# A change to a kernel

A Trainium2 kernel in raw Bass. Each change is traced through the code before it is run; then its result is given, and at the end why.

## The inputs

From the reference program:

~~~python
kernel_name = 'mk_xattn_ffn_d1_seqx_r2_4f4bd9'
~~~

The reference program's inputs, by name, type and shape:

~~~text
x: float32 [8, 512, 2048]
ctx_4096: float32 [8, 512, 2048]
L0_ffn_A_w: float32 [512, 2048]
L0_ffn_B_w: float32 [2048, 512]
L0_ffn_Wq_w: float32 [16, 2048]
L0_ffn_keys: float32 [64, 16]
~~~

## The kernel

This version passes the check below. Parts that the changes do not touch are left out, as marked.

~~~python
from contextlib import ExitStack
import numpy as np
import concourse.bass as bass
from concourse import mybir
F32 = mybir.dt.float32
F32R = mybir.dt.float32r
ALU = mybir.AluOpType
ACT = mybir.ActivationFunctionType
B, L, D = 8, 512, 2048
P = 128
CH = 512
GPB = D // CH
# ... lines 13 to 18 left out
NFFN, EXPERTS, RANK, RDIM, TOPE = 512, 64, 8, 16, 16
# ... lines 20 to 22 left out
KD = D // P
KN = NFFN // P
# ... lines 25 to 28 left out
def transform_tables():
# ... lines 30 to 64 left out
    for par in range(2):
        for fn in (cos, sin):
            for half in range(2):
# ... lines 68 to 75 left out
                elif half == 0:
# ... lines 77 to 104 left out
def build_program(nc, x, ctx, a_w, b_w, wq_w, keys, tables, out):
    with ExitStack() as st:
        place = [st]
        def sb(name, shape, dt=F32):
            return place[0].enter_context(nc.sbuf_tensor(name, shape, dt))
# ... lines 110 to 113 left out
            return place[0].enter_context(nc.psum_tensor(name, shape, F32))
        def sem(name):
            return st.enter_context(nc.semaphore(name))
        ident, pace = sb("ident", [P, P]), sb("pace", [P, 32])
        bn_x, norm_x = sb("bn_x", [P, LT, GPB, 6]), [sb(f"norm_x{n}", [P, LT, 2]) for n in range(2)]
        rstd2, shift2 = sb("rstd2", [P, TT]), sb("shift2", [P, TT])
        early = ExitStack()
        place[0] = early
        xfs, v_cyc, v_neg = [None, None], [None, None], [None, None]
        xfs[0], half_fold, stat_in = sb("xf0", [P, 4, CH]), sb("half_fold", [P, 4, CH]), sb("stat_in", [P, LT, CH])
        xfs[1], vf = sb("xf1", [P, 4, CH]), sb("vf", [P, 4, CH])
        fwd, v_last = sb("fwd", [P, 13, P]), sb("v_last", [P, CH])
        v_cyc[0], v_neg[0] = sb("v_cyc0", [P, 6, CH]), sb("v_neg0", [P, 6, CH])
        p_f, lags = sb("p_f", [P, 4, CH]), sb("lags", [P, 2, L])
        e, pick = sb("e", [P, CT, L]), sb("pick", [P, CT, L])
        v_neg[1], v_cyc[1] = sb("v_neg1", [P, 6, CH]), sb("v_cyc1", [P, 6, CH])
        w_hi, w_lo = sb("w_hi", [P, LT, CH], F32R), sb("w_lo", [P, LT, CH], F32R)
        wts_hi, wts_lo = sb("wts_hi", [P, 16, P], F32R), sb("wts_lo", [P, 16, P], F32R)
        prod = sb("prod", [P, 2, 4, CH])
        r_f, back = sb("r_f", [P, 8, CH]), sb("back", [P, 12, P])
        att_sb = sb("att_sb", [P, 4, CH])
        ones, rstd, shift = sb("ones", [P, 2]), sb("rstd", [P, LT]), sb("shift", [P, LT])
        consts = sb("consts", [P, 1 + LT])
        top, exp_top = sb("top", [P, CT, 16]), sb("exp_top", [P, CT, TOPK])
        neg_max, exp_sum, inv_sum = sb("neg_max", [P, CT]), sb("exp_sum", [P, CT]), sb("inv_sum", [P, CT])
        evac_ps = [ps(f"evac{s}", [P, CH]) for s in range(2)]
        lag_ps = [ps(f"lag{s}", [P, L]) for s in range(2)]
        pair_ps = ps("pair", [P, 4, CH])
        early.close()
        place[0] = st
        rows = [sb(f"rows{n}", [P, D]) for n in range(2)]
        xin, cin = sb("xin", [P, D // 2]), sb("cin", [P, D // 2])
# ... lines 146 to 153 stand in the diff
        score_exp, gate = sb("score_exp", [P, EXPERTS]), sb("gate", [P, EXPERTS])
        zg = sb("zg", [P, NFFN])
        zt_hi, zt_lo = sb("zt_hi", [P, KN, P], F32R), sb("zt_lo", [P, KN, P], F32R)
        b_in = under("b_in", [P, 4, KN, 512])
        b_lo, b_hi = sb("b_lo", [P, 4, KN, 512], F32R), sb("b_hi", [P, 4, KN, 512], F32R)
        tp_ps = [ps(f"tp{n}", [P, 4, P]) for n in range(2)]
        z_ps, sc_ps, zt_ps = ps("z", [P, NFFN]), ps("score_sums", [P, 512]), ps("zt", [P, KN, P])
        out_ps = [ps(f"out{n}", [P, 512]) for n in range(2)]
        start_loaded, tables_loaded, fwd_loaded, tables_split = (
            sem("start_loaded"), sem("tables_loaded"), sem("fwd_loaded"), sem("tables_split"))
        stat_loaded, stat_used = sem("stat_loaded"), sem("stat_used")
        norm_step, root_done, norm_ready = sem("norm_step"), sem("root_done"), sem("norm_ready")
        consts_set = sem("consts_set")
        x_loaded = [sem(f"x_loaded{n}") for n in range(2)]
        v_loaded, last_loaded, normed = sem("v_loaded"), sem("last_loaded"), sem("normed")
        x_half, x_ready, v_half, v_ready = sem("x_half"), sem("x_ready"), sem("v_half"), sem("v_ready")
        evac_ready, evac_act, evac_dve, minus_done = sem("evac_ready"), sem("evac_act"), sem("evac_dve"), sem("minus_done")
        dc_ready, dc_put = sem("dc_ready"), sem("dc_put")
        w_hi_done, w_lo_done = sem("w_hi_done"), sem("w_lo_done")
        pair_ready, prod_ready, add_done = sem("pair_ready"), sem("prod_ready"), sem("add_done")
        lag_ready, odd_copied, corr_summed = sem("lag_ready"), sem("odd_copied"), sem("corr_summed")
        topk_step, exp_done, inv_done, picked = sem("topk_step"), sem("exp_done"), sem("inv_done"), sem("picked")
        weighted, w_folded = sem("weighted"), sem("w_folded")
        even_copied, att_done, stored = sem("even_copied"), sem("att_done"), sem("stored")
        rows_loaded = [[sem(f"rows_loaded{n}_{h}") for h in range(2)] for n in range(RING)]
        small_loaded, xin_loaded, out_stored = sem("small_loaded"), sem("xin_loaded"), sem("out_stored")
        cin_loaded, c_added = sem("cin_loaded"), sem("c_added")
        part_loaded = [sem(f"part_loaded{n}") for n in range(PARTS)]
# ... lines 182 to 188 stand in the diff
        z_ready, zg_ready, zt_ready, zt_hi_done, zt_lo_done = (
            sem("z_ready"), sem("zg_ready"), sem("zt_ready"), sem("zt_hi_done"), sem("zt_lo_done"))
        out_ready, out_taken = sem("out_ready"), sem("out_taken")
        x_t = x.rearrange("b (j p) d -> b p j d", p=P)
        ctx_t = ctx.rearrange("b (j p) d -> b p j d", p=P)
        att_t = out.rearrange("b (j p) d -> b p j d", p=P)
        x_halves = x.rearrange("b l d -> (b l) d").rearrange("(h p) d -> h p d", p=P // 2)
        out_quarters, out_eighths = (out.rearrange("b l d -> (b l) d").rearrange("(h p) d -> h p d", p=P // n) for n in (4, 8))
        out_halves = out.rearrange("b l d -> (b l) d").rearrange("(h p) d -> h p d", p=P // 2)
        def at_tile(arr, t, pieces=2):
            return arr[bass.ds(pieces * t, pieces)].rearrange("h p d -> (h p) d")
        def quarter(r, off):
            return (3 + r + off) % GPB, (3 + r + off) // GPB
        def at_group(arr, k, r, off):
            q, later = quarter(r, off)
            return arr[bass.ds(k + later, 1), :, :, q * CH:(q + 1) * CH].rearrange("o p j c -> (o p) j c")
        def turned(l):
            return (evac_ps[0][:], pair_ps[:, 2, :], pair_ps[:, 3, :], evac_ps[1][:])[l]
        def left_in(t):
            return evac_ps[t][:] if t < 2 else lag_ps[t - 2][:]
        def is_step(i, n):
            return isinstance(i, int) and i == n
        def evac_cyc(i, n):
            return n if is_step(i, 0) else 12 * i - 4 + n
        def evac_neg(i, n):
            return 4 + n if is_step(i, 0) else 12 * i + n
        def evac_wt(i, n):
            return 12 * i + 4 + n - (8 if is_step(i, GROUPS) else 0)
        def pair_x(i, n):
            return n if is_step(i, 0) else 8 * i - 6 + n
        def pair_w(i, n):
            return 8 * i - 4 + n - (2 if is_step(i, GROUPS) else 0)
        def pair_out(i, n):
            return 8 * i + n - (2 if is_step(i, GROUPS) else 0)
        def prod_x(i, n):
            return n if is_step(i, 0) else 6 * i - 4 + n
        def prod_w(i, n):
            return 6 * i - 2 + n - (2 if is_step(i, GROUPS) else 0)
# ... lines 227 to 244 left out
        HALVES = (slice(0, D // 2), slice(D // 2, D))
# ... lines 246 to 249 left out
        def tp_at(t, q):
            return 4 * t + q
        def out_at(t, q):
            return 4 * t + q
        def later_tile(u):
            return not (isinstance(u, int) and u + 2 >= TT)
# ... lines 256 to 267 left out
        def _(sp):
# ... lines 269 to 292 left out
            def body(k, r, a, b, f, s):
                i = 4 * k + 3 + r
                if i + 2 < GROUPS:
                    sp.wait_ge(pair_ready, pair_x(i, 1) + 1)
# ... lines 297 to 330 left out
                to = at_tile(out_eighths, u - 1, 8) if h == 0 else at_tile(out_quarters, u - 1, 4)
                sp.dma_start(to[:, HALVES[h]], rows[r][:, HALVES[h]]).then_inc(out_stored, 16)
            def last_group(i):
                sp.wait_ge(stored, 16 * GPB)
                sp.wait_ge(pair_ready, pair_x(i - 1, 1) + 1)
                sp.wait_ge(stat_used, LT * (1 + GPB * (B - 1)))
                for h in range(2):
                    load_rows(0, 0, h)
                load_others(0, 0, 0)
                sp.wait_ge(v_ready, i + 1)
                for h in range(2):
                    load_rows(0, 1, h)
                sp.wait_ge(pair_ready, pair_x(i, 1) + 1)
                load_part(0)
                sp.wait_ge(evac_ready, evac_neg(i, 3) + 1)
                sp.wait_ge(dc_ready, i + 1)
                load_part(1)
                load_part(2)
                load_others(0, 0, 1)
                sp.wait_ge(prod_ready, prod_w(i, 3) + 1)
                sp.wait_ge(dc_put, i)
                load_part(3)
                load_others(0, 1, 0)
            def last_step(i):
                sp.wait_ge(evac_ready, evac_wt(i, 3) + 1)
                for h in range(2):
                    load_rows(0, 2, h)
                load_others(0, 1, 1)
                sp.wait_ge(prod_ready, prod_w(i, 1) + 1)
                for h in range(2):
                    load_rows(0, 3, h)
                sp.wait_ge(pair_ready, pair_w(i, 3) + 1)
# ... lines 363 to 370 stand in the diff
            steps(body)
            def tile_step(u, k, r, a, b, f):
                if later_tile(u) and not (isinstance(u, int) and u < 2):
                    sp.wait_ge(out_stored, 16 * (2 * u - 2))
                    load_rows(k, 3 + r, 1)
                if later_tile(u):
                    load_others(k, 3 + r, 1)
                if later_tile(u + 1):
                    load_others(k, 4 + r, 0)
                if is_step(u, 1):
                    sp.wait_ge(stored, 16 * GROUPS)
                if b:
                    store_half(u, r, 0)
                    if later_tile(u + 1):
                        sp.wait_ge(out_stored, 16 * (2 * u - 1))
                        load_rows(k, 4 + r, 0)
                    store_half(u, r, 1)
            each_tile(sp, tile_step)
            sp.wait_ge(out_stored, 2 * 16 * TT)
        @block.tensor
        def _(pe):
            def split_mm(out, lhs_hi, lhs_lo, rhs_hi, rhs_lo, start, stop):
                nc.tensor.matmul(out, lhs_hi, rhs_hi, start=start, stop=False)
                nc.tensor.matmul(out, lhs_hi, rhs_lo, start=False, stop=False)
                return nc.tensor.matmul(out, lhs_lo, rhs_hi, start=False, stop=stop)
            def turn_tile(t, q):
                if q == 0:
# ... lines 398 to 407 stand in the diff
                def ctx_cyclic():
                    pe.wait_ge(v_ready, i + 1)
                    for n, fold in enumerate((0, 3, 2, 1)):
                        if n < 2:
                            if not is_step(i, 0):
                                pe.wait_ge(picked, CT * (i - 1) + n + 1)
                        else:
                            pe.wait_ge(evac_act, 6 * i + n - 1)
                        nc.tensor.matmul(evac_ps[n % 2][:], fwd[:, n, :], vf[:, fold, :], start=True, stop=True).then_inc(evac_ready, 1)
                def x_spectrum(n):
                    if n == 0:
                        pe.wait_ge(x_ready, i + 1)
                    if is_step(i, 1):
                        pe.wait_ge(prod_ready, prod_x(0, n) + 1)
                    elif not is_step(i, 0):
                        if n == 0:
                            pe.wait_ge(even_copied, i - 1)
                        else:
                            pe.wait_ge(att_done, i - 1)
                    for part, (t, fold) in enumerate(((4, 0), (1, 3)) if n == 0 else ((2, 2), (3, 1))):
                        last = nc.tensor.matmul(pair_ps[:, 2 * n + part, :], fwd[:, t, :], xfs[i % 2][:, fold, :], start=True, stop=True)
                    last.then_inc(pair_ready, 1)
                def ctx_negacyclic():
                    for n in range(4):
                        if n < 3:
                            pe.wait_ge(evac_act, 6 * i + 3 + n)
                        else:
                            pe.wait_ge(evac_dve, 2 * i + 1)
                        t = 5 + 4 * (n // 2) + 2 * (n % 2)
                        first, second = (3, 1) if n % 2 == 0 else (0, 2)
                        nc.tensor.matmul(evac_ps[n % 2][:], fwd[:, t, :], vf[:, first, :], start=True, stop=False)
                        nc.tensor.matmul(evac_ps[n % 2][:], fwd[:, t + 1, :], vf[:, second, :], start=False, stop=True).then_inc(evac_ready, 1)
                def turn_weights():
# ... lines 441 to 443 left out
                    for l in range(LT):
                        if l == 0 and a:
                            pe.wait_ge(evac_act, 6 * i + 6)
                        elif l == 1 and a:
                            pe.wait_ge(prod_ready, prod_x(i, 1) + 1)
                        elif l == 1:
                            pe.wait_ge(att_done, i - 1)
                        elif l == 3 and a:
                            pe.wait_ge(evac_dve, 2 * i + 2)
                        for t in range(CT):
                            last = nc.tensor.transpose(turned(l)[:, t * P:(t + 1) * P], pick[:, t, l * P:(l + 1) * P], ident[:])
                        last.then_inc(evac_ready, 1)
                def corr(tiles):
                    if is_step(i, 0):
                        pe.wait_ge(tables_loaded, 16 * 5)
                    pe.wait_ge(add_done, prod_x(i, 1) + 1)
                    for t in tiles:
                        if t >= 2:
                            pe.wait_ge(corr_summed, corr_at(i, t - 2, 1))
                        elif not is_step(i, 0):
                            pe.wait_ge(picked, CT * (i - 1) + 3 + t)
                        ch = slice(t * P, (t + 1) * P)
                        for part, cols in enumerate((slice(0, L // 2), slice(L // 2, L))):
                            for par in range(2):
                                last = nc.tensor.matmul(lag_ps[t % 2][:, cols], p_f[:, 2 * par + part, ch], lags[:, par, cols],
                                                        start=par == 0, stop=par == 1)
                        last.then_inc(lag_ready, 1)
                def weights_spectrum(n):
                    blk = W_BLOCKS[n]
                    if n >= 2:
                        pe.wait_ge(prod_ready, prod_w(i, n - 2) + 1)
                    elif a:
                        pe.wait_ge(prod_ready, prod_x(i, n) + 1)
                    elif n == 0:
# ... lines 478 to 483 left out
                    for part, first in sorted(enumerate((cos_in, sin_in)), key=lambda pf: pf[1]):
                        if n == 0:
                            pe.wait_ge(w_lo_done, LT * (i - 1) + first + 2)
                        for h in range(2):
                            t = 4 * blk + 2 * part + h
                            last = split_mm(pair_ps[:, 2 * (n % 2) + part, :], wts_hi[:, t, :], wts_lo[:, t, :],
                                            w_hi[:, first + h, :], w_lo[:, first + h, :], h == 0, h == 1)
                    last.then_inc(pair_ready, 1)
                def out_row(bank, n):
                    row = ((5, 7, 0), (4, 6, 1), (5, 7, 2), (4, 6, 3))[bank][n]
                    return nc.tensor.matmul(pair_ps[:, bank, :], back[:, 3 * bank + n, :], r_f[:, row, :], start=n == 0, stop=n == 2)
                if a:
                    ctx_cyclic()
                    x_spectrum(0)
                    x_spectrum(1)
                    ctx_negacyclic()
                if b:
                    turn_weights()
                if a:
                    corr((0, 1))
                if b:
                    for n in range(4):
                        weights_spectrum(n)
                if is_step(i, GROUPS):
                    turn_tile(0, 0)
                    turn_tile(0, 1)
                if a:
                    corr((2, 3))
                if b:
                    pe.wait_ge(prod_ready, prod_w(i, 2) + 1)
                    pe.wait_ge(add_done, prod_w(i, 1) + 1)
                    for bank in (0, 1):
                        out_row(bank, 0)
                        out_row(bank, 1)
                    pe.wait_ge(prod_ready, prod_w(i, 3) + 1)
                    for bank in (2, 3):
                        out_row(bank, 0)
# ... lines 521 to 550 stand in the diff
                    pe.wait_ge(zg_ready, u)
                    for m in range(KN):
# ... lines 553 to 566 stand in the diff
                def out_bank(q):
                    if is_step(u, 1) and q == 0:
                        pe.wait_ge(part_hi, PARTS)
                        pe.wait_ge(part_lo, PARTS)
                    if not (is_step(u, 1) and q < 2):
                        pe.wait_ge(out_taken, out_at(u - 1, q) - 1)
                    for m in range(KN):
                        last = split_mm(out_ps[q % 2][:], zt_hi[:, m, :], zt_lo[:, m, :],
                                        b_hi[:, q, m, :], b_lo[:, q, m, :], m == 0, m == KN - 1)
                    last.then_inc(out_ready, 1)
                if f:
                    turn_tile(u + 1, 0)
                    turn_tile(u + 1, 1)
                if b:
                    pe.wait_ge(zt_hi_done, u)
                    pe.wait_ge(zt_lo_done, u)
# ... lines 583 to 592 stand in the diff
            each_tile(pe, tile_step)
        @block.vector
        def _(dve):
            held = [0]
            def hold(sem_, value):
                dve.wait_ge(sem_, value)
                nc.vector.memset(pace[:, held[0] % 32:held[0] % 32 + 1], 0.0)
                held[0] += 1
            def statistics(src, q, n, tiles=range(LT)):
                for j in tiles:
                    op = nc.vector.bn_stats(bn_x[:, j, q, :], src[:, j, :])
                    if n is not None:
                        op.then_inc(stat_used, 1)
            def means(m):
                if not is_step(m, 0):
                    hold(norm_ready, NORM_OPS * m)
                for j in range(LT):
                    nc.vector.bn_aggr(norm_x[0][:, j, :], bn_x[:, j, :, :].rearrange("p g s -> p (g s)")).then_inc(norm_step, 1)
            def invert(m):
                dve.wait_ge(root_done, 3 * m + 3)
                nc.vector.reciprocal(norm_x[1][:, :, 1], norm_x[1][:, :, 1]).then_inc(norm_step, 1)
            dve.wait_ge(start_loaded, 16 * GPB)
            for q, buf in enumerate((e[:], pick[:], p_f[:], r_f[:, 4:8, :])):
                statistics(buf, q, None)
            nc.vector.memset(pace[:], 0.0).then_inc(stat_used, LT)
            hold(stat_used, LT)
            means(0)
            invert(0)
            mean2, root2, near2 = norm_x[0][:, 0, :], norm_x[1][:, 0, 0:1], norm_x[1][:, 0, 1:2]
            bn_x2 = bn_x[:, 0, :, :]
            def part_low(n):
                dve.wait_ge(part_hi, n + 1)
                nc.vector.tensor_tensor(part_of(n, a_lo, b_lo), part_of(n, a_in, b_in), part_of(n, a_hi, b_hi).bitcast(F32),
                                        ALU.subtract).then_inc(part_lo, 1)
# ... lines 627 to 633 stand in the diff
                for q in (2 * h, 2 * h + 1):
                    nc.vector.bn_stats(bn_x2[:, q, :], rows[slot][:, q * 512:(q + 1) * 512]).then_inc(stat2_step, 1)
            def tile_mean(t):
                hold(stat2_step, 9 * t + 4)
                nc.vector.bn_aggr(mean2, bn_x2.rearrange("p g s -> p (g s)")).then_inc(stat2_step, 1)
                dve.wait_ge(stat2_step, 9 * t + 5)
                nc.vector.tensor_scalar(root2, mean2[:, 1:2], EPS, None, ALU.add).then_inc(stat2_step, 1)
            def tile_normalizer(t):
                col = bass.ds(t, 1)
                dve.wait_ge(root2_done, t + 1)
                nc.vector.reciprocal(near2, near2).then_inc(stat2_step, 1)
                dve.wait_ge(stat2_step, 9 * t + 7)
                nc.vector.tensor_tensor(root2, root2, near2, ALU.mult).then_inc(stat2_step, 1)
                dve.wait_ge(stat2_step, 9 * t + 8)
                nc.vector.scalar_tensor_tensor(root2, root2, -0.5, near2, ALU.mult, ALU.mult).then_inc(stat2_step, 1)
                dve.wait_ge(stat2_step, 9 * t + 9)
                nc.vector.scalar_tensor_tensor(rstd2[:, col], root2, 1.5, near2, ALU.add, ALU.mult).then_inc(norm2_ready, 1)
                dve.wait_ge(norm2_ready, 2 * t + 1)
                nc.vector.scalar_tensor_tensor(shift2[:, col], mean2[:, 0:1], -1.0, rstd2[:, col],
                                               ALU.mult, ALU.mult).then_inc(norm2_ready, 1)
            def body(k, r, a, b, f, s):
                i = 4 * k + 3 + r
                cur, before = (r + 1) % 2, r % 2
                def products(idx, pair, vs, plus_one):
                    c_ps, s_ps = (pair_ps[:, 2 * pair + part, :].unsqueeze(1).broadcast_to((P, 2, CH)) for part in range(2))
                    slot = prod[:, pair, :, :]
                    if not (isinstance(idx, int) and idx < 2):
                        dve.wait_ge(add_done, idx - 1)
                    if plus_one:
                        nc.vector.scalar_tensor_tensor(slot[:, 0:2, :], c_ps, 1.0, vs[:, 0:2, :], ALU.add, ALU.mult)
                    else:
                        nc.vector.tensor_tensor(slot[:, 0:2, :], c_ps, vs[:, 0:2, :], ALU.mult)
# ... lines 666 to 685 left out
                def topk(t, stage):
# ... lines 687 to 689 left out
                    elif stage == 1:
                        dve.wait_ge(topk_step, topk_at(i, t, 0))
                        op = nc.vector.tensor_scalar(neg_max[:, t:t + 1], top[:, t, 0:1], -1.0, None, ALU.mult)
                    elif stage == 2:
                        op = nc.vector.match_replace(pick[:, t, :], top[:, t, 0:8], e[:, t, :], NEG)
                    elif stage == 3:
                        hold(topk_step, topk_at(i, t, 2))
                        op = nc.vector.max(top[:, t, 8:16], pick[:, t, :])
                    elif stage == 4:
# ... lines 699 to 724 left out
                if a:
                    for n in range(2):
                        dve.wait_ge(pair_ready, pair_x(i, n) + 1)
# ... lines 728 to 763 left out
                if b:
                    for n in range(4):
                        blk = W_BLOCKS[n]
                        dve.wait_ge(pair_ready, pair_w(i, n) + 1)
# ... lines 768 to 773 left out
                        products(prod_w(i, n), n % 2, vs, blk < 2)
# ... lines 775 to 777 left out
                            tile_normalizer(0)
                if last_step:
                    tile_low(0, 0)
                    tile_low(0, 1)
                    part_low(0)
                    tile_low(0, 2)
                    tile_low(0, 3)
                    part_low(1)
                    part_low(2)
                if a:
                    topk_stages((0, 1), range(6))
                    for t in (0, 1):
                        choose(t)
                    sums_of((2, 3))
                    topk_stages((2, 3), range(4))
                if is_step(i, GROUPS - 1):
                    choose_last()
                if b:
                    dve.wait_ge(even_copied, i)
                    dve.wait_ge(pair_ready, pair_out(i, 1) + 1)
                    nc.vector.tensor_tensor(att_sb[:, 0:2, :], att_sb[:, 2:4, :], pair_ps[:, 2:4, :], ALU.add)
                    nc.vector.tensor_tensor(att_sb[:, 2:4, :], att_sb[:, 2:4, :], pair_ps[:, 2:4, :], ALU.subtract).then_inc(att_done, 1)
                if a and not is_step(i, GROUPS - 1):
                    choose_last()
                if last_step:
                    part_low(3)
                    half_statistics(1, 1, 0)
                    half_statistics(1, 1, 1)
                    tile_mean(1)
                    tile_normalizer(1)
            steps(body)
# ... lines 809 to 815 stand in the diff
                    nc.vector.tensor_scalar(best_neg[:], best[:, 0:1], -1.0, None, ALU.mult).then_inc(route_step, 1)
                    nc.vector.match_replace(rest[:], best[:, 0:8], scores[:], NEG).then_inc(route_step, 1)
                    hold(route_step, 5 * u + 3)
                    nc.vector.max(best[:, 8:16], rest[:]).then_inc(route_step, 1)
                    hold(route_step, 5 * u + 4)
                    nc.vector.match_replace(rest[:], best[:, 8:16], rest[:], NEG).then_inc(route_step, 1)
                if b:
                    dve.wait_ge(zt_hi_done, u)
                    nc.vector.tensor_tensor(zt_lo[:], zt_ps[:], zt_hi[:].bitcast(F32), ALU.subtract).then_inc(zt_lo_done, 1)
                if a:
                    dve.wait_ge(gate_exp, 2 * u + 2)
                    nc.vector.reciprocal(gate_inv[:], gate_sum[:]).then_inc(gate_step, 1)
                    dve.wait_ge(gate_step, 2 * u + 1)
                    dve.wait_ge(route_step, 5 * u + 5)
                    nc.vector.tensor_scalar(gate[:], rest[:], NEG, gate_inv[:], ALU.is_equal, ALU.mult).then_inc(gate_step, 1)
                    dve.wait_ge(gate_step, 2 * u + 2)
                    nc.vector.tensor_tensor(gate[:], gate[:], score_exp[:], ALU.mult).then_inc(gate_ready, 1)
                if not b:
                    part_low(4)
                    part_low(5)
                if a:
                    dve.wait_ge(gate_ready, u + 1)
                    dve.wait_ge(z_ready, u + 1)
                    if b:
                        dve.wait_ge(zt_ready, u)
                    nc.vector.tensor_tensor(zg[:].rearrange("p (e r) -> p e r", r=RANK),
                                            z_ps[:].rearrange("p (e r) -> p e r", r=RANK),
                                            gate[:].unsqueeze(2).broadcast_to((P, EXPERTS, RANK)), ALU.mult).then_inc(zg_ready, 1)
                def add_out(q):
                    if b:
                        cols = slice(q * 512, (q + 1) * 512)
                        dve.wait_ge(out_ready, out_at(u - 1, q) + 1)
# ... lines 848 to 860 left out
                    tile_low(u + 1, 3)
                if not b:
                    part_low(6)
                    part_low(7)
                    half_statistics(u + 2, (r + 3) % RING, 0)
                if later_tile(u):
                    half_statistics(u + 2, (r + 3) % RING, 1)
                    tile_mean(u + 2)
                add_out(2)
                add_out(3)
                if later_tile(u):
                    tile_normalizer(u + 2)
            each_tile(dve, tile_step)
        @block.scalar
        def _(act):
            def norm(k, r, off, tiles):
                for j in tiles:
                    t = slice(j, j + 1)
                    part = xfs[(3 + r + off) % 2][:, j, :]
                    nc.scalar.activation(part, part, ACT.Identity, bias=shift[:, t], scale=rstd[:, t]).then_inc(normed, 1)
            def norm_inputs(k, r, off):
                g = 4 * k + 3 + r + off
                act.wait_ge(x_loaded[g % 2], 16 * (g // 2 + 1))
                act.wait_ge(norm_ready, NORM_OPS * (k + quarter(r, off)[1]) + NORM_OPS)
            def root(m):
                mv, y = norm_x
                act.wait_ge(norm_step, NORM_STEPS * m + LT)
                nc.scalar.activation(y[:, :, 0], mv[:, :, 1], ACT.Identity, bias=consts[:, 0:1], scale=-0.5).then_inc(root_done, 1)
                nc.scalar.activation(mv[:, :, 0], mv[:, :, 0], ACT.Copy, scale=-1.0).then_inc(root_done, 1)
                act.wait_ge(root_done, 3 * m + 1)
                nc.scalar.activation(y[:, :, 1], y[:, :, 0], ACT.Sqrt, scale=-2.0).then_inc(root_done, 1)
            def part_high(n):
# ... lines 893 to 900 stand in the diff
            def norm_tile(t, slot):
                act.wait_ge(norm2_ready, 2 * t + 2)
                col = bass.ds(t, 1)
                nc.scalar.activation(xn[:], rows[slot][:], ACT.Identity, bias=shift2[:, col],
                                     scale=rstd2[:, col]).then_inc(xn_ready, 1)
            act.wait_ge(consts_set, 2)
            root(0)
            norm_inputs(-1, 1, 0)
            norm(-1, 1, 0, range(LT))
            def body(k, r, a, b, f, s):
                i = 4 * k + 3 + r
                cur, before = (r + 1) % 2, r % 2
                def evac_from(bank, n, dst):
                    act.wait_ge(evac_ready, n + 1)
                    nc.scalar.activation(dst, evac_ps[bank][:], ACT.Copy).then_inc(evac_act, 1)
                def minus(dst, src, n):
                    act.wait_ge(evac_act, n)
                    nc.scalar.activation(dst, src, ACT.Copy, scale=-1.0).then_inc(minus_done, 1)
                def weigh(g, t):
                    act.wait_ge(inv_done, CT * g + t + 1)
                    act.wait_ge(picked, CT * g + t + 1)
                    nc.scalar.activation(e[:, t, :], e[:, t, :], ACT.Copy, scale=inv_sum[:, t:t + 1]).then_inc(weighted, 1)
                def odd_copies(tiles):
                    for t in tiles:
                        act.wait_ge(lag_ready, CT * i + t + 1)
                        nc.scalar.activation(e[:, t, L // 2:L], lag_ps[t % 2][:, L // 2:L], ACT.Copy).then_inc(odd_copied, 1)
                def big_exp(g, t):
                    act.wait_ge(topk_step, topk_at(g, t, 2))
                    nc.scalar.activation(e[:, t, :], e[:, t, :], ACT.Exp, bias=neg_max[:, t:t + 1]).then_inc(exp_done, 1)
                def top_exp(g, t):
                    act.wait_ge(topk_step, topk_at(g, t, 3))
                    nc.scalar.activation(exp_top[:, t, :], top[:, t, 0:TOPK], ACT.Exp, bias=neg_max[:, t:t + 1],
                                         accum_out=exp_sum[:, t:t + 1]).then_inc(exp_done, 1)
                if a:
                    if b and not is_step(i, 1):
                        act.wait_ge(prod_ready, prod_w(i - 1, 3) + 1)
                    for part in range(2):
                        evac_from(part, evac_cyc(i, part), v_cyc[cur][:, part, :])
# ... lines 939 to 943 left out
                if a:
                    for part in range(2):
                        evac_from(part, evac_cyc(i, 2 + part), v_cyc[cur][:, 3 + part, :])
# ... lines 947 to 959 left out
                if is_step(i, 0):
                    act.wait_ge(tables_loaded, 16 * 5)
                    nc.scalar.activation(wts_hi[:].rearrange("p n m -> p (n m)"),
                                         r_f[:, 0:4, :].rearrange("p n c -> p (n c)"), ACT.Copy).then_inc(tables_split, 1)
                if b:
                    for l in range(LT):
                        act.wait_ge(evac_ready, evac_wt(i, l) + 1)
                        nc.scalar.activation(w_hi[:, l, :], turned(l), ACT.Copy).then_inc(w_hi_done, 1)
# ... lines 968 to 974 left out
                if is_step(i, GROUPS):
                    act.wait_ge(prod_ready, prod_w(i - 1, 3) + 1)
# ... lines 977 to 981 left out
                    act.wait_ge(prod_ready, prod_w(i, 1) + 1)
# ... lines 983 to 985 left out
                if b:
                    act.wait_ge(add_done, prod_w(i, 2) + 1)
                    act.wait_ge(dc_ready, i)
                    nc.scalar.activation(r_f[0:1, 0, :], v_cyc[before][0:1, 0, :], ACT.Copy).then_inc(dc_put, 1)
                if a:
                    for t in (0, 1):
                        big_exp(i, t)
                    for t in (0, 1):
                        top_exp(i, t)
                    odd_copies((2, 3))
                    for t in (0, 1):
                        weigh(i, t)
                if is_step(i, GROUPS - 1):
                    for t in (2, 3):
                        big_exp(i, t)
                    for t in (2, 3):
                        top_exp(i, t)
                    for t in (2, 3):
                        weigh(i, t)
                if is_step(i, GROUPS):
                    act.wait_ge(prod_ready, prod_w(i, 3) + 1)
                    act.wait_ge(dc_put, i)
                    for q in range(3):
                        tile_high(0, q)
                if b:
                    act.wait_ge(pair_ready, pair_out(i, 0) + 1)
                    if not is_step(i, 1):
                        act.wait_ge(stored, 16 * (i - 1))
                    nc.scalar.activation(att_sb[:, 2:4, :], pair_ps[:, 0:2, :], ACT.Copy).then_inc(even_copied, 1)
                if is_step(i, GROUPS):
                    tile_high(0, 3)
                    tile_root(1)
# ... lines 1018 to 1027 stand in the diff
                if b:
                    act.wait_ge(zt_ready, u)
                    if not is_step(u, 1):
                        act.wait_ge(out_ready, out_at(u - 2, 3) + 1)
                    nc.scalar.activation(zt_hi[:], zt_ps[:], ACT.Copy).then_inc(zt_hi_done, 1)
                if a:
                    act.wait_ge(route_step, 5 * u + 3)
                    if b:
                        act.wait_ge(gate_ready, u)
                    nc.scalar.activation(score_exp[:], scores[:], ACT.Exp, bias=best_neg[:]).then_inc(gate_exp, 1)
                    act.wait_ge(route_step, 5 * u + 4)
                    nc.scalar.activation(best_exp[:], best[:], ACT.Exp, bias=best_neg[:], accum_out=gate_sum[:]).then_inc(gate_exp, 1)
                if not b:
                    act.wait_ge(pair_ready, pair_out(GROUPS, 1) + 1)
                    part_high(4)
                    part_high(5)
                if f:
                    for q in range(4):
                        if q == 0 and a:
                            act.wait_ge(z_ready, u + 1)
                        tile_high(u + 1, q)
                if not b:
                    act.wait_ge(stored, 16 * GROUPS)
                    part_high(6)
                    part_high(7)
                if later_tile(u):
                    tile_root(u + 2)
            each_tile(act, tile_step)
        @block.gpsimd
        def _(pool):
            def begin_fold_x(g):
                xf = xfs[g % 2]
# ... lines 1060 to 1081 left out
            def add_products(idx, slot, dst):
                pool.wait_ge(prod_ready, idx + 1)
                nc.gpsimd.tensor_tensor(dst, prod[:, slot, 0:2, :], prod[:, slot, 2:4, :], ALU.add).then_inc(add_done, 1)
# ... lines 1085 to 1124 left out
            def body(k, r, a, b, f, s):
# ... lines 1126 to 1148 left out
                if b:
                    if not is_step(i, 1):
                        pool.wait_ge(pair_ready, pair_out(i - 1, 1) + 1)
                    for n in range(4):
                        blk = W_BLOCKS[n]
                        add_products(prod_w(i, n), n % 2, r_f[:, 2 * blk:2 * blk + 2, :])
# ... lines 1155 to 1170 left out
def laid_out(name, a):
    if name in _INS[:2]:
        return a[:, ROWS, :]
    if name == "L0_ffn_A_w":
        return a.reshape(NFFN, 4, 4, P).transpose(1, 3, 2, 0).reshape(4, P, D)
    if name == "L0_ffn_B_w":
        return a.reshape(4, 512, KN, P).transpose(0, 3, 2, 1).reshape(4, P, D)
    if name == "L0_ffn_Wq_w":
        wide = np.zeros((P, KD, 32), a.dtype)
        wide[:, :, :RDIM] = a.reshape(RDIM, KD, P).transpose(2, 1, 0)
        return wide.reshape(P, KD * 32)
    tall = np.zeros((4, 32, EXPERTS), a.dtype)
    tall[:, :RDIM] = a.T
    return tall.reshape(P, EXPERTS)
def kernel(**inputs):
# ... lines 1186 to 1198 left out
    out = nc.dram_tensor("out_0_dram", (B, L, D), _mybir.dt.float32, kind="ExternalOutput").ap()
# ... lines 1200 to 1202 left out
~~~

## The check

Each version is built for the chip and then run in the instruction-level simulator with its race detector on. The run must end, and the outputs must be finite and agree with the reference within bounds. A version can fail by a data race, a semaphore race, a deadlock, NaN or inf, wrong values, a read of memory that it has not written, or a refusal by the build. The simulator fills memory that was never written with NaN and refuses most reads of bytes that still belong to an earlier tile.

## Change 1, to the kernel above

~~~diff
--- before.py
+++ after.py
@@ -146,8 +146,8 @@
         a_in = under("a_in", [P, KD, NFFN])
         a_lo, a_hi = sb("a_lo", [P, KD, NFFN], F32R), sb("a_hi", [P, KD, NFFN], F32R)
         rows += [sb(f"rows{n}", [P, D]) for n in range(2, RING)]
-        xn, xt = sb("xn", [P, D]), sb("xt", [P, 2, KD, P], F32R)
-        wq, keys4, q_sb = sb("wq", [P, KD, 32]), sb("keys4", [P, EXPERTS]), sb("q_sb", [P, 2, P])
+        xn, xt, xt_full = sb("xn", [P, D]), sb("xt", [P, 2, KD, P], F32R), sb("xt_full", [P, 2, 4, P])
+        wq, keys4, q_sb = sb("wq", [P, KD, 32]), sb("keys4", [P, EXPERTS]), sb("q_sb", [P, P])
         best, best_neg, best_exp = sb("best", [P, TOPE]), sb("best_neg", [P, 1]), sb("best_exp", [P, TOPE])
         gate_sum, gate_inv = sb("gate_sum", [P, 1]), sb("gate_inv", [P, 1])
         scores, rest = sb("scores", [P, EXPERTS]), sb("rest", [P, EXPERTS])
@@ -182,7 +182,8 @@
         part_hi, part_lo = sem("part_hi"), sem("part_lo")
         x2_added, stat2_step, root2_done, norm2_ready = (
             sem("x2_added"), sem("stat2_step"), sem("root2_done"), sem("norm2_ready"))
-        xn_ready, tp_ready, tp_hi, tp_lo = sem("xn_ready"), sem("tp_ready"), sem("tp_hi"), sem("tp_lo")
+        xn_ready, tp_ready = sem("xn_ready"), sem("tp_ready")
+        tp_hi, tp_lo, tp_full = sem("tp_hi"), sem("tp_lo"), sem("tp_full")
         q_ready, q_copied, sc_ready, sc_copied = sem("q_ready"), sem("q_copied"), sem("sc_ready"), sem("sc_copied")
         route_step, gate_exp, gate_step, gate_ready = (
             sem("route_step"), sem("gate_exp"), sem("gate_step"), sem("gate_ready"))
@@ -363,8 +364,8 @@
                 sp.dma_start(wq[:].rearrange("p m r -> p (m r)"), wq_w).then_inc(small_loaded, 16)
                 sp.dma_start(keys4[:], keys).then_inc(small_loaded, 16)
                 load_part(4)
+                sp.wait_ge(add_done, prod_w(i, 3) + 1)
                 load_part(5)
-                sp.wait_ge(add_done, prod_w(i, 3) + 1)
                 load_part(6)
                 load_part(7)
                 load_others(0, 2, 0)
@@ -398,10 +399,22 @@
                     pe.wait_ge(xn_ready, t + 1)
                 n = tp_at(t, q)
                 if not (isinstance(n, int) and n < 2):
-                    pe.wait_ge(tp_lo, n - 1)
+                    pe.wait_ge(tp_full, n - 1)
                 for m in range(4):
                     last = nc.tensor.transpose(tp_ps[q % 2][:, m, :], xn[:, (4 * q + m) * P:(4 * q + m + 1) * P], ident[:])
                 last.then_inc(tp_ready, 1)
+            def queries(t, q):
+                if is_step(t, 0):
+                    if q == 0:
+                        pe.wait_ge(small_loaded, 32)
+                elif q == 0:
+                    pe.wait_ge(sc_copied, t)
+                    pe.wait_ge(q_copied, t)
+                pe.wait_ge(tp_full, tp_at(t, q) + 1)
+                for j in range(4):
+                    last = nc.tensor.matmul(sc_ps[32 * j:32 * j + 32, 0:P], wq[:, 4 * q + j, :], xt_full[:, q % 2, j, :],
+                                            start=q == 0, stop=q == 3)
+                last.then_inc(q_ready, 1)
             pe.wait_ge(fwd_loaded, 16)
             def body(k, r, a, b, f, s):
                 i = 4 * k + 3 + r
@@ -521,30 +534,22 @@
                         out_row(bank, 1)
                     if is_step(i, GROUPS):
                         turn_tile(0, 2)
+                        queries(0, 0)
                     pe.wait_ge(add_done, prod_w(i, 2) + 1)
                     pe.wait_ge(dc_put, i)
                     out_row(0, 2)
                     out_row(1, 2).then_inc(pair_ready, 1)
                     if is_step(i, GROUPS):
                         turn_tile(0, 3)
+                        queries(0, 1)
                     pe.wait_ge(add_done, prod_w(i, 3) + 1)
                     out_row(2, 2)
                     out_row(3, 2).then_inc(pair_ready, 1)
             steps(body)
             def tile_step(u, k, r, a, b, f):
                 if a:
-                    pe.wait_ge(tp_hi, tp_at(u, 3) + 1)
-                    pe.wait_ge(tp_lo, tp_at(u, 3) + 1)
-                    if is_step(u, 0):
-                        pe.wait_ge(small_loaded, 32)
-                    else:
-                        pe.wait_ge(sc_copied, u)
-                    for g in range(KD // 4):
-                        for j in range(4):
-                            kt = 4 * g + j
-                            last = nc.tensor.matmul(sc_ps[32 * j:32 * j + 32, 0:2 * P], wq[:, kt, :], xt[:, :, kt, :].bitcast(F32),
-                                                    start=g == 0, stop=g == KD // 4 - 1)
-                    last.then_inc(q_ready, 1)
+                    queries(u, 2)
+                    queries(u, 3)
                 if b:
                     if is_step(u, 1):
                         pe.wait_ge(att_done, GROUPS)
@@ -553,14 +558,15 @@
                         last = nc.tensor.transpose(zt_ps[:, m, :], zg[:, m * P:(m + 1) * P], ident[:])
                     last.then_inc(zt_ready, 1)
                 if a:
+                    pe.wait_ge(tp_hi, tp_at(u, 3) + 1)
+                    pe.wait_ge(tp_lo, tp_at(u, 3) + 1)
                     for kt in range(KD):
                         if is_step(u, 0) and kt % 4 == 0:
                             pe.wait_ge(part_hi, kt // 4 + 1)
                             pe.wait_ge(part_lo, kt // 4 + 1)
                         if kt == 4:
                             pe.wait_ge(q_copied, u + 1)
-                            nc.tensor.matmul(sc_ps[:, 2 * P:2 * P + EXPERTS], q_sb[:, 0, :], keys4[:], start=True, stop=False)
-                            nc.tensor.matmul(sc_ps[:, 2 * P:2 * P + EXPERTS], q_sb[:, 1, :], keys4[:], start=False, stop=True).then_inc(sc_ready, 1)
+                            nc.tensor.matmul(sc_ps[:, P:P + EXPERTS], q_sb[:], keys4[:], start=True, stop=True).then_inc(sc_ready, 1)
                         last = split_mm(z_ps[:], xt[:, 0, kt, :], xt[:, 1, kt, :], a_hi[:, kt, :], a_lo[:, kt, :],
                                         kt == 0, kt == KD - 1)
                     last.then_inc(z_ready, 1)
@@ -583,10 +589,12 @@
                     out_bank(0)
                 if f:
                     turn_tile(u + 1, 2)
+                    queries(u + 1, 0)
                 if b:
                     out_bank(1)
                 if f:
                     turn_tile(u + 1, 3)
+                    queries(u + 1, 1)
                 if b:
                     out_bank(2)
                     out_bank(3)
@@ -627,7 +635,7 @@
             def tile_low(t, q):
                 dve.wait_ge(tp_hi, tp_at(t, q) + 1)
                 part = slice(4 * q, 4 * q + 4)
-                nc.vector.tensor_tensor(xt[:, 1, part, :], tp_ps[q % 2][:], xt[:, 0, part, :].bitcast(F32),
+                nc.vector.tensor_tensor(xt[:, 1, part, :], xt_full[:, q % 2, :, :], xt[:, 0, part, :].bitcast(F32),
                                         ALU.subtract).then_inc(tp_lo, 1)
             def half_statistics(t, slot, h):
                 dve.wait_ge(x2_added, 2 * t + h + 1)
@@ -809,7 +817,7 @@
             def tile_step(u, k, r, a, b, f):
                 if a:
                     dve.wait_ge(sc_ready, u + 1)
-                    nc.vector.tensor_copy(scores[:], sc_ps[:, 2 * P:2 * P + EXPERTS]).then_inc(sc_copied, 1)
+                    nc.vector.tensor_copy(scores[:], sc_ps[:, P:P + EXPERTS]).then_inc(sc_copied, 1)
                     hold(sc_copied, u + 1)
                     nc.vector.max(best[:, 0:8], scores[:]).then_inc(route_step, 1)
                     dve.wait_ge(route_step, 5 * u + 1)
@@ -893,8 +901,14 @@
                 act.wait_ge(part_loaded[n], 16)
                 nc.scalar.activation(part_of(n, a_hi, b_hi), part_of(n, a_in, b_in), ACT.Copy).then_inc(part_hi, 1)
             def tile_high(t, q):
-                act.wait_ge(tp_ready, tp_at(t, q) + 1)
-                nc.scalar.activation(xt[:, 0, 4 * q:4 * q + 4, :], tp_ps[q % 2][:], ACT.Copy).then_inc(tp_hi, 1)
+                n = tp_at(t, q)
+                if not (isinstance(n, int) and n < 2):
+                    act.wait_ge(q_ready, n - 1)
+                    act.wait_ge(tp_lo, n - 1)
+                act.wait_ge(tp_ready, n + 1)
+                nc.scalar.activation(xt_full[:, q % 2, :, :], tp_ps[q % 2][:], ACT.Copy).then_inc(tp_full, 1)
+                act.wait_ge(tp_full, n + 1)
+                nc.scalar.activation(xt[:, 0, 4 * q:4 * q + 4, :], xt_full[:, q % 2, :, :], ACT.Copy).then_inc(tp_hi, 1)
             def tile_root(t):
                 act.wait_ge(stat2_step, 9 * t + 6)
                 nc.scalar.activation(norm_x[1][:, 0, 1:2], norm_x[1][:, 0, 0:1], ACT.Sqrt).then_inc(root2_done, 1)
@@ -1018,10 +1032,10 @@
             steps(body)
             def tile_step(u, k, r, a, b, f):
                 if a:
-                    act.wait_ge(q_ready, u + 1)
+                    act.wait_ge(q_ready, 4 * u + 4)
                     if b:
                         act.wait_ge(sc_ready, u)
-                    nc.scalar.activation(q_sb[:].rearrange("p s t -> p (s t)"), sc_ps[:, 0:2 * P], ACT.Copy).then_inc(q_copied, 1)
+                    nc.scalar.activation(q_sb[:], sc_ps[:, 0:P], ACT.Copy).then_inc(q_copied, 1)
                 if f and a:
                     act.wait_ge(tp_ready, tp_at(u, 3) + 1)
                     norm_tile(u + 1, (r + 2) % RING)
~~~

### Trace

1. Hunks in order.
- Allocations: new `xt_full` [P,2,4,P] (4096 B per partition) follows `xt`; `q_sb` shrinks from 1024 to 512 B; everything declared later shifts.
- Semaphores: `tp_full` is new.
- SP `last_step`: the wait on `add_done` moves ahead of `load_part(5)`.
- PE: `turn_tile` waits on `tp_full`; new `queries` accumulates in `sc_ps` columns 0:P, one quadrant per j.
- PE last group: `queries(0,0)` and `queries(0,1)` sit between output rows.
- PE `tile_step`: `queries(u,2)` and `queries(u,3)`; the score matmul moves to columns P:P+64; `queries(u+1,0)` and `(u+1,1)` follow the turns.
- DVE: `tile_low` reads `xt_full`; `scores` reads the new columns.
- ACT: `tile_high` goes through `xt_full`; the `q_ready` count becomes 4u+4; `q_sb` is one copy.

2. Can the last group deadlock? PE issues turns 0 and 1, giving `tp_ready` 2. ACT reaches `tile_high(0,0)` after `prod_ready` for `prod_w(i,3)`, which needs only spectra that PE issued earlier. `tp_full` reaches 2. PE's turn 2 needs `tp_full` 1, and `queries(0,0)` needs `small_loaded` 32 and `tp_full` 1. The small loads precede the moved wait on SP. `tile_high(0,2)` needs `q_ready` 1, `tp_lo` 1 and `tp_ready` 3; DVE's `tile_low(0,0)` supplies `tp_lo`. PE then issues rows (0,2) and (1,2), turn 3 (`tp_full` 2) and `queries(0,1)` (`tp_full` 2). ACT's `even_copied` copy needs `pair_out(i,0)`, which is issued. `tile_high(0,3)` needs `q_ready` 2, `tp_lo` 2, `tp_ready` 4. DVE's `tile_low(0,3)` follows. No cycle.

3. Middle trip, u=5: turn n=24 waits `tp_full` 23; `tile_high(6,0)` waits `q_ready` 23 and `tp_lo` 23, both from tile 5. Turn 26 waits `tp_full` 25; `queries(6,0)` waits `sc_copied` 6 and `q_copied` 6, both reached in step 5. `tile_high(6,2)`, n=26, waits `q_ready` 25 from `queries(6,0)`. In step 6, `queries(6,2)` and `(6,3)` give `q_ready` 28 = 4·6+4. The last tile has no f, so nothing remains pending.

4. Does the shared `sc_ps` bank lose partial sums? The Trainium skill's PSUM page says `first_mm` clears bits of the bank over the written quadrants. Each j writes its own quadrant, starts at q=0 and ends at q=3. The score matmul starts only after `q_copied` u+1, so all four parts are finished and read. The next `queries(u+1,0)` follows `sc_copied`, so it cannot clear an open group. That place closes.

5. `xt_full` slot reuse: ACT's rewrite of slot q%2 waits `q_ready` n-1 and `tp_lo` n-1, the PE and DVE readers of piece n-2; its own reader on ACT precedes `tp_hi`, which `tile_low` awaited. The `tp_ps` bank is read only by ACT's first copy, and `tp_full` guards it. Both copies have legal operands, and the plain-fp32 query matmul reads written bytes.

6. Space, in bytes above the common start E (ident through `shift2`; about 1344 B with TT=32). Late layout:
- `rows0,1` 0–16384; `xin`,`cin` to 24576; `a_lo` (with `a_in` under it) to 57344; `a_hi` to 90112.
- `rows2,3` to 106496; `xn` to 114688; `xt` to 131072; `xt_full` to 135168; `wq` to 137216; `keys4` to 137472; `q_sb` to 137984.
- The small best/gate buffers take about 140 to 224 B, to about 138208; `scores`, `rest`, `score_exp`, `gate` to 139232; `zg` to 141280; `zt_hi`,`zt_lo` to 145376.
- `b_lo` to 178144; `b_hi` to 210912.
With E the total is about 212256, under about 212,800 (about 208 KiB), so on this sum it fits.

7. The shift must be checked against the early layout, because SP loads late buffers while the last group still uses early ones. Early offsets: `xf0`, `half_fold`, `stat_in`, `xf1`, `vf` to 40960; `fwd` 47616; `v_last` 49664; `v_cyc0` 61952; `v_neg0` 74240; `p_f` 82432; `lags` 86528; `e` 94720; `pick` 102912; `v_neg1` 115200; `v_cyc1` 127488; `w_hi` 135680; `w_lo` 143872; `wts_hi` 152064; `wts_lo` 160256; `prod` 176640; `r_f` 193024; `back` 199168; `att_sb` 207360.
The old waits agree with this map: rows 2 wait for the transposes of `pick`, and part 3 of A (49152–57344, `v_cyc0`) waits for `dc_put`.

8. Which early bytes do the B parts hit? The body of `load_part` and `part_of` is left out; eight parts over A's 32768 B and B's 32768 B, with PE waiting one per four `kt`, give 8192 B each.
- Part 4: 145376–153568, in `wts_hi`/`wts_lo`; the `pair_w(i,3)` wait covers it.
- Part 5: 153568–161760, now entering `prod` at 160256; formerly it ended at 158176. The moved `add_done` wait covers it.
- Part 6: 161760–169952, `prod`, covered.
- Part 7: 169952–178144. `prod` ends at 176640, so about 1504 B fall in `r_f` row 0 (176640–178688). Before the change it ended at 174560, inside `prod`.

9. Is row 0 of `r_f` free when part 7 is loaded? SP waits only `sp.wait_ge(add_done, prod_w(i, 3) + 1)`, then `load_part(5)`, `(6)`, `(7)`. Row 0 is read by `out_row(0, 2)`: tuple `(5, 7, 0)[2]` is 0, the whole 512 columns. That PE read comes after `add_done` for n=2, `dc_put`, turn 2 and `queries(0,0)`. Its completion is seen in `pair_ready` for `pair_out(i,0)`, on which SP does not wait here. `add_done` for n=3 comes from Pool and depends on DVE's products, not on that matmul. ACT's `dc_put` copy into `r_f[0:1, 0, :]` is not awaited by SP for this i either. The padding uncertainty of about 84 B does not remove the 1504 B overlap. So the DMA write and the PE read are unordered.

10. Other shifted areas: `b_hi` part 4 (178144–186336, `r_f`) is written after `pair_out(GROUPS,1)`; part 5 ends at 194528, in `back`, also done; parts 6 and 7 reach `att_sb` and wait `stored`. `wq` spans `w_hi`/`w_lo`, covered by `pair_w(i,3)`. `xt_full` lies on `w_hi`, first written after `prod_w(i,3)`. These close.

11. Forecast: the handshake of the new query path holds and no deadlock shows. The fault expected first is the part 7 load running into row 0 of `r_f` while the last group's output row still reads it. The conflict has no ordering edge on any schedule, so the race detector should report it.

Verdict before the run: it fails with a data race (chance of passing: 9 in 100).

### Result

The version failed with a data race.

~~~text
RaceCondition: Single-core race (core 0)
WRITE(b_in) without proper synchronization with prior op READ(r_f) which is PE instruction #3469, but this WRITE is only synchronized with PE instructions through #3444. The current op is SDMA packets on HWDGE queue of SP (qSPDynamicHW) engines 0,1,2,3,4,5,6,7,8,9,10,11,12,13,14,15 (#190 on engine 0).
Prior Instruction I-5327 :  PE Matmult wait:S[dc_put]>=32 out=[dt.float32@pair_set:[[2048, 128], [1, 512]]] in=[dt.float32@r_f_set:[[4096, 128], [1, 512]], dt.float32@back_set+256:[[1536, 128], [1, 128]]] start_tensor_calc=False stop_tensor_calc=True tile_size=(128, 128) tile_position=(0, 0) 
Current Instruction I-411 :  SP DMACopy out=[dt.float32@b_in_set+6144:[[8192, 128], [1, 2048]]] in=[dt.float32@in_L0_ffn_B_w_dram_set+786432:[[2048, 128], [1, 2048]]] queue=qSPDynamicHW mode=Copy oob_is_err=True cce_op=AluOpType.bypass single_packet=False ant_dge_precooked=True  update:S[part_loaded7]+=16
~~~

## Trying a fix

Step 9 found this fault. `b_in_set+6144` updating `part_loaded7` is part 7; the PE read of `r_f_set`, #3469 with wait `dc_put` 32, is `out_row(0, 2)`. The SP queue's wait reaches PE only through #3444. Part 7 needs `pair_ready` above `pair_out(i, 0)`; parts 5 and 6 end below `r_f`.

~~~diff
--- before.py
+++ after.py
@@ -368,4 +368,5 @@
                 load_part(5)
                 load_part(6)
+                sp.wait_ge(pair_ready, pair_out(i, 0) + 1)
                 load_part(7)
                 load_others(0, 2, 0)
~~~

The added count comes from `out_row(1, 2)`, behind `out_row(0, 2)` on PE, so row 0 is free when part 7 lands. PE needs only the earlier small loads and `tp_full` to get there, so no cycle appears, and no byte moves. The remaining risk is a hidden race where `b_hi` part 7 now also reaches the early constants and top buffers, though its `stored` wait should cover them. Chance of passing: 86 in 100.

The patched version passed the check.

The passing run confirms the wait before `load_part(7)`; the patched version was not run on a chip. The patch cures the race, and the nearest increment after the read supplies the order. It holds back part 7 and also `load_others(0, 2, 0)`. The body of `load_others` is left out, but in the kernel that passed before change 1 this call had no such wait before it, so it could probably stand ahead of the new one. The forecast's "PE needs only the earlier small loads and `tp_full`" is false: PE also waits on `add_done` for `prod_w(i, 2)` and on `dc_put`.

## Why change 1 failed

Overlapping bytes need an order between the last reader and the new writer. The skill's architecture overview calls unsynced access to the same memory a real hazard, so a chip can return wrong attention output (not run). Before the change the `add_done` wait sufficed, since part 7 stayed inside `prod`. The Trainium skill's TensorE page says matmuls complete in order, so an increment on a later matmul covers the read.

The trace in hindsight. The forecast was right. Step 9 decided it, on the offsets of steps 6 to 8.

Step 2 is false in "needs only spectra that PE issued earlier": `products` also has `dve.wait_ge(add_done, idx - 1)`, a count that Pool raises. Step 7 is false in "(49152–57344, `v_cyc0`)": `v_last` ends at 49664, so the first 512 B lie there.

The part size in step 8 rested on the left-out `load_part` and `part_of`; the message's 2048 elements at `b_in_set+6144` confirm 8192 B each. Step 6's ring of four rows and TT=32 also rest on left-out lines. The patched version passed with one wait added and the rest of the new query path unchanged, which agrees with the places that the trace closed.

To carry over. When a change grows or moves buffers laid out over earlier ones that are still in use, recompute the byte range of each write to them, by DMA or by an engine, and check that it is ordered after the last reads and writes of every early buffer it now reaches.
